# A change to a kernel

A Trainium2 kernel in raw Bass. Each change is traced through the code before it is run; then its result is given, and at the end why.

## The inputs

The reference program's inputs, by name, type and shape:

~~~text
x: float32 [4096, 128]
adj: float32 [4096, 4096]
L0_gnn_W1: float32 [128, 128]
L0_gnn_b1: float32 [128]
L0_gnn_W2: float32 [128, 128]
L0_gnn_b2: float32 [128]
L1_gnn_ff0_w: float32 [2, 128, 128]
L1_gnn_ff1_w: float32 [2, 128, 128]
L1_gnn_attn_w: float32 [2, 256]
L1_gnn_g1: float32 [128]
L1_gnn_b1: float32 [128]
L1_gnn_g2: float32 [128]
L1_gnn_b2: float32 [128]
~~~

## The kernel

This version passes the check below. Parts that the changes do not touch are left out, as marked.

~~~python
from contextlib import ExitStack
import concourse.bass as bass
from concourse import mybir
F32 = mybir.dt.float32
F32R = mybir.dt.float32r
BF16 = mybir.dt.bfloat16
U8 = mybir.dt.uint8
I32 = mybir.dt.int32
ALU = mybir.AluOpType
ACT = mybir.ActivationFunctionType
AX_X = mybir.AxisListType.X
P = 128
GW = 512
BPG = GW // P
JC = 4
RING = 4
MVW = 2 * (P + 1)
WINDOW = 64.0
LN_EPS = 1e-5
TINY = 1e-30
def bcast(column, n):
    return column.unsqueeze(2).broadcast_to([column.shape[0], column.shape[1], n])
def build(nc, t, out):
    N, C = t["x"].shape
    K = t["ff0"].shape[0]
    B = N // P
    NG = N // GW
    NC = B // JC
    NI = B // RING
# ... lines 30 to 32 left out
    with ctx:
        block_scope = ctx
        def sb(name, shape, dtype, scope=None):
            return (scope or block_scope).enter_context(nc.sbuf_tensor(name, shape, dtype))
        def sem(name):
            return block_scope.enter_context(nc.semaphore(name))
        x1 = sb("x1", [P, B, C], F32)
        xnT_acc = sb("xnT_acc", [P, B, C], F32)
        ident = sb("ident", [P, P], F32)
        ident2 = sb("ident2", [P, P], U8)
        zeros = sb("zeros", [P, GW], BF16)
        w1 = sb("w1", [P, C], F32)
        w2 = sb("w2", [P, C], F32)
        b1bc = sb("b1bc", [P, C], F32)
        b2bc = sb("b2bc", [P, C], F32)
# ... lines 48 to 52 left out
        wa = sb("wa", [P, K * 2], F32)
        was = sb("was", [P, P], F32)
        half = sb("half", [P, B], F32)
# ... lines 56 to 63 stand in the diff
        st = sb("st", [P, B, K * 2], F32)
        span = sb("span", [P, 2 * K], F32)
        top = sb("top", [P, 2 * K], F32)
        npass_f = sb("npass_f", [P, 2], F32)
        npass = sb("npass", [P, 1], I32)
        gref = sb("gref", [P, 2], F32)
        uu = sb("uu", [P, B], F32)
        vv = sb("vv", [P, B], F32)
        UU = sb("UU", [P, B], F32)
        VV = sb("VV", [P, B], F32)
        mstar = sb("mstar", [P, B], F32)
        tm = [sb(f"tm{n}", [P, B], F32) for n in range(5)]
        first = ExitStack()
        rowbuf = sb("rowbuf", [P, 2, N], F32, first)
        colbuf = sb("colbuf", [P, RING, N], F32, first)
        xw_g = sb("xw_g", [P, B, C], F32, first)
        mtile = sb("mtile", [P, 2, N], U8, first)
        stat = sb("stat", [P, RING, C], F32, first)
        diag = sb("diag", [P, RING, C], F32, first)
# ... lines 83 to 85 left out
        MV = [sb(f"MV{w}", [P, B, MVW], F32R) for w in range(2)]
# ... lines 87 to 89 left out
        X = sb("X", [P, 2, JC, GW], BF16)
        mring = sb("mring", [P, 2, JC, GW], U8)
        num = sb("num", [P, B, C + 1], F32)
        ev = sb("ev", [P, 2, 2, MVW], F32)
        tbuf = X[:, :, :, :].rearrange("p a b c -> p (a b c)").bitcast(F32).rearrange("p (a n) -> p a n", a=4)
# ... lines 95 to 101 stand in the diff
        mask_loaded = sems("mask_loaded0 mask_loaded1")
        xw_done, xw_ready, rowsum_done, deg_step, deg_ready, pow_ready = sems(
# ... lines 104 to 111 stand in the diff
            "h_done h_ready s_done negs_ready num_zeroed pass_step factors_ready exp_ready")
        prod_ready, hi_ready, mv_ready, x_made, p_made, q_made, bank_done = sems(
# ... lines 114 to 120 stand in the diff
        xnT = xnT_acc[:, :, :].rearrange("p b c -> p (b c)")
        acc = xnT_acc
        prod = [ev[:, w, :, :].rearrange("p a n -> p (a n)")[:, 0:GW] for w in range(2)]
        def block_of(tensor, b):
            return tensor[:, bass.ds(b, 1), :].rearrange("p o n -> p (o n)")
        def dram_block(tensor, b):
            return tensor[bass.ds(b, 1), :, :].rearrange("o p n -> (o p) n")
        def group(k):
# ... lines 129 to 137 stand in the diff
            (attnT[:, :, :], t["attnT"]),
            (x1[:, :, :], t["x"].rearrange("(b p) c -> p b c", p=P)),
# ... lines 140 to 154 stand in the diff
        block = ctx.enter_context(nc.Block())
        @block.sync
        def _(sp):
            with sp.Fori(0, NI) as i:
                for u in range(RING):
# ... lines 160 to 162 left out
                    sp.wait_ge(pe_block, b + 1)
                    sp.dma_start(colbuf[:, u, :], dram_block(adj_cols, b)).then_inc(col_loaded[u], 16)
            with sp.Fori(0, NI) as i:
                for u in range(RING):
                    b = i * RING + u
                    sp.wait_ge(pe_block, b + B + 1)
                    sp.wait_ge(mask_made, b + B + 1)
                    sp.dma_start(colbuf[:, u, :], dram_block(adj_cols, b)).then_inc(col_loaded[u], 16)
# ... lines 171 to 173 left out
            with sp.Fori(0, n * K) as q:
                with sp.Fori(0, NG) as g:
                    for c in range(NC):
                        sp.wait_ge(x_made, (q * GC + g * NC + c + 1) * JC)
                        sp.sem_inc(loads_started, 1)
                        sp.dma_start(mring[:, c % SN, :, :],
                                     mask_dram[bass.ds(g, 1), :, cols(c, JC), :].rearrange("o p b n -> (o p) b n"))\
                            .then_inc(mask_loaded[c % SN], 16)
            for k in range(NG):
                sp.wait_ge(out_ready, k + 1)
                sp.dma_start(out_v[:, group(k), :], acc[:, group(k), :]).then_inc(stored, 16)
            sp.wait_ge(stored, 16 * NG)
        @block.gpsimd
        def _(pool):
            pool.sem_inc(num_added, EV_CREDIT)
            pool.memset(ident[:, :], 0.0).then_inc(ident_ready, 1)
            pool.memset(half[:, :], -0.5).then_inc(ident_ready, 1)
            pool.wait_ge(ident_ready, 2)
            pool.affine_select(out=ident[:, :], in_=ident[:, :], compare_op=ALU.not_equal, fill=1.0, base=0,
# ... lines 193 to 210 stand in the diff
            for head in range(K):
                if head:
                    pool.wait_ge(att_t_done, head * NG)
# ... lines 214 to 219 stand in the diff
                            s = ev[:, ib % SN, 0, :]
                            row = block_of(num, g * BPG + ib)
                            pool.wait_ge(ev_ready, e * 2 + (2 + BANK_CREDIT))
                            pool.tensor_tensor(s, s, ev[:, ib % SN, 1, :], ALU.add).then_inc(add_step, 1)
                            pool.wait_ge(add_step, e * 2 + 1)
                            pool.tensor_tensor(s[:, 0:C + 1], s[:, 0:C + 1], s[:, C + 1:MVW], ALU.add)\
# ... lines 226 to 244 stand in the diff
                act.sem_inc(mask_stored[s], STORE_CREDIT)
            for k in range(NG):
# ... lines 247 to 252 stand in the diff
                    act.wait_ge(hw_done, k - 1)
                act.activation(hT[:, k % SN, :], ps[:, k, :], ACT.Relu).then_inc(hT_ready, 1)
            act.wait_ge(g_ready, NG)
            with act.Fori(0, NI) as i:
                for u in range(RING):
                    b = i * RING + u
                    act.wait_ge(pe_block, b + B + 1)
                    act.activation(stat[:, u, :], block_of(xw_g, b), ACT.Copy).then_inc(g_copied, 1)
                    act.wait_ge(mask_made, b + (1 + MASK_CREDIT))
                    act.dma_start(mask_dram[:, :, bass.ds(b, 1), :].rearrange("g p o n -> p g (o n)"),
# ... lines 263 to 312 stand in the diff
                    act.activation(uu[:, :], tm[0][:, :], ACT.Exp)
                    act.activation(vv[:, :], tm[0][:, :], ACT.Exp, scale=0.01)
                    act.activation(UU[:, :], tm[2][:, :], ACT.Exp)
                    act.activation(VV[:, :], tm[3][:, :], ACT.Exp).then_inc(exp_ready, 1)
                    def high_part(c):
                        for w in range(2):
                            act.wait_ge(prod_ready, q * (2 * NG) + (2 * c + w + 1))
                            act.activation(MV[w][:, group(c), 0:C], prod[w].rearrange("p (b c) -> p b c", c=C), ACT.Copy)\
                                .then_inc(hi_ready, 1)
                    def expand(g, c):
# ... lines 323 to 325 left out
                        act.activation(PQ[:, c % SN, 1, :, :].rearrange("p b n -> p (b n)"),
                                       X[:, c % SN, :, :].rearrange("p b n -> p (b n)"), ACT.Relu,
                                       scale=-1.0, bias=small[:, 8:9]).then_inc(q_made, 1)
                    def scale_sums(g):
                        for ib in range(BPG):
                            gi = q * NG + g
                            act.wait_ge(num_added, gi * BPG + (ib + 1))
                            for w in range(2):
                                act.wait_ge(bank_done, gi * (NC * BANKS) + ((NC - 1) * BANKS + ib * 2 + w + 1 + DONE_CREDIT))
                                act.activation(ev[:, ib % SN, w, :], ps[:, ib * 2 + w, 0:MVW], ACT.Copy,
                                               scale=(UU, VV)[w][:, bass.ds(g * BPG + ib, 1)]).then_inc(ev_ready, 1)
# ... lines 337 to 351 left out
        def _(v):
            steps = [0]
            def step(instruction):
                steps[0] += 1
                instruction.then_inc(dve_step, 1)
                v.wait_ge(dve_step, steps[0])
# ... lines 358 to 367 left out
            with v.Fori(0, NI) as i:
                for u in range(RING):
# ... lines 370 to 384 left out
                    v.tensor_tensor(small[:, 5:6], small[:, 4:5], small[:, 1:2], ALU.mult).then_inc(deg_step, 1)
                    v.wait_ge(deg_step, b * DS + 5)
                    v.wait_ge(pe_block, b + 1)
                    v.tensor_scalar(stat[:, u, :], block_of(xw_g, b), small[:, 4:5], None, ALU.mult)
                    v.tensor_scalar(diag[:, u, :], ident[:, :], small[:, 5:6], None, ALU.mult).then_inc(stat_ready, 1)
            step(v.tensor_tensor(d2_all[:, :], d_all[:, :], d_all[:, :], ALU.mult))
            for k in range(NG):
                v.wait_ge(hw_done, k + 1)
                v.tensor_tensor(xw_g[:, group(k), :], ps[:, k, :].rearrange("p (b c) -> p b c", c=C),
                                bcast(d2_all[:, group(k)], C), ALU.mult).then_inc(g_ready, 1)
            with v.Fori(0, NI) as i:
                for u in range(RING):
                    b = i * RING + u
                    v.wait_ge(col_loaded[u], i * 16 + 16 * (NI + 1))
                    v.wait_ge(mask_stored[u % SN], i * 32 + 16 * (u // SN + 1))
                    v.tensor_scalar(mtile[:, u % SN, :], colbuf[:, u, :], 0.0, 2.0, ALU.is_gt, ALU.mult)\
                        .then_inc(tile_step, 1)
# ... lines 402 to 432 stand in the diff
                last = v.tensor_reduce(span[:, K + head:K + head + 1], st[:, :, 2 * head + 1], AX_X, ALU.min)
            step(last)
            v.tensor_scalar(span[:, K:2 * K], span[:, K:2 * K], -1.0, None, ALU.mult).then_inc(span_ready, 1)
            v.wait_ge(top_ready, 1)
            step(v.tensor_tensor(npass_f[:, :], top[:, 0:K], top[:, K:2 * K], ALU.add))
# ... lines 438 to 484 stand in the diff
                step(v.tensor_copy(gref[:, 0:1], top[:, head:head + 1]))
                if head:
                    step(v.memset(mstar[:, :], 0.0))
                v.wait_ge(num_zeroed, head + 1)
                v.wait_ge(h_ready, (head + 1) * NG)
                v.wait_ge(negs_ready, (head + 1) * NG)
                with v.Fori(n * head, n * (head + 1)) as q:
                    done = [0]
                    def pstep(instruction):
                        done[0] += 1
                        instruction.then_inc(pass_step, 1)
                        v.wait_ge(pass_step, q * PASS_STEPS + done[0])
                    v.wait_ge(num_added, q * (NG * BPG) + EV_CREDIT)
# ... lines 498 to 511 left out
                    pstep(v.tensor_tensor(mstar[:, :], mstar[:, :], tm[3][:, :], ALU.subtract))
                    pstep(v.tensor_tensor(tm[2][:, :], tm[4][:, :], mstar[:, :], ALU.subtract))
# ... lines 514 to 537 stand in the diff
                        v.wait_ge(mask_loaded[s], q * (8 * GC) + g * (8 * NC) + 16 * (c // SN + 1))
                        v.wait_ge(q_made, at + 1)
                        v.wait_ge(p_made, at + 1)
                        for j in range(JC):
                            v.scalar_tensor_tensor(out=X[:, s, j, :], in0=negs[:, bass.ds(g * GW, GW)],
                                                   scalar=st[:, c * JC + j, t_col:t_col + 1], in1=mring[:, s, j, :],
                                                   op0=ALU.is_le, op1=ALU.subtract).then_inc(x_made, 1)
                        v.wait_ge(bank_done, at * BANKS + BANKS)
                        for j in (0, 2):
                            v.wait_ge(x_made, at * JC + (j + 2 + X_CREDIT))
                            last = v.tensor_scalar(PQ[:, s, 0, j:j + 2, :].rearrange("p b n -> p (b n)"),
# ... lines 549 to 565 stand in the diff
            def multiply(*args, **kw):
# ... lines 567 to 572 stand in the diff
                own = ps[:, bass.ds(i, 1), cols(u)].rearrange("p o n -> p (o n)")
                last = multiply(own, stat[:, u, :], ident[:, :], start=False, stop=False)
                if extra:
                    last = multiply(own, b1bc[:, :], diag[:, u, :], start=False, stop=False)
# ... lines 577 to 584 stand in the diff
            pe.wait_ge(zeros_ready, 3)
# ... lines 586 to 598 stand in the diff
                    last = multiply(ps[:, k, cols(ib)], hT[:, k % SN, cols(ib)], w2[:, :], start=True, stop=True)
                last.then_inc(hw_done, 1)
# ... lines 601 to 623 stand in the diff
                last = multiply(ps[:, 0, cols(head, 2)], ff0[:, head, :], attnT[:, head, :], start=True, stop=True)
            last.then_inc(wa_done, 1)
            pe.wait_ge(wa_ready, 1)
            for b in range(B):
# ... lines 628 to 634 stand in the diff
                        pe.wait_ge(ev_ready, n * (head * NG * 8) + BANK_CREDIT)
                    for ib in range(BPG):
                        last = multiply(ps[:, k, cols(ib)], xnT[:, cols(k * BPG + ib)], ff0T[:, head, :],
                                        start=True, stop=True)
                    last.then_inc(h_done, 1)
                pe.wait_ge(was_ready, head + 1)
                for k in range(NG):
                    pe.wait_ge(h_ready, head * NG + k + 1)
# ... lines 643 to 654 stand in the diff
                                ib, w = bank // 2, bank % 2
                                if c == 0:
# ... lines 657 to 662 left out
                if head + 1 < K:
                    head_start(head + 1)
# ... lines 665 to 671 stand in the diff
                            last = pe.transpose(ps[:, 2 * (k % 4), cols(ib)], num[:, k * BPG + ib, 0:C], ident[:, :])
                        last.then_inc(att_t_done, 1)
                    if k:
                        m = head * NG + k - 1
                        pe.wait_ge(att_t_ready, m + 1)
                        if k > 4:
                            pe.wait_ge(y_read, 2 * (m - 4) + 2)
# ... lines 679 to 681 left out
                        last.then_inc(y_done, 1)
                if head + 1 < K:
                    pe.wait_ge(y_read, 2 * (head + 1) * NG)
# ... lines 685 to 707 left out
~~~

## The check

Each version is built for the chip and then run in the instruction-level simulator with its race detector on. The run must end, and the outputs must be finite and agree with the reference within bounds. A version can fail by a data race, a semaphore race, a deadlock, NaN or inf, wrong values, a read of memory that it has not written, or a refusal by the build. The simulator fills memory that was never written with NaN and refuses most reads of bytes that still belong to an earlier tile. The race detector takes semaphore waits and drains, with what follows from them, as order. Queue order serves between TensorE's matmuls and transposes, except in the row-tile case below; on another engine it does not order a compute instruction's write after an earlier compute instruction's read, whatever the distance. It also counts as data races, when nothing orders them, two engines on one PSUM bank and 32-partition quadrant, reads included; two matmuls from different row tiles of one tiling mode into one bank and quadrant; and two Pool instructions in which different Q7 cores both read or both write the same 16 partitions, the cores being counted from each operand's start partition. A wait on an engine's compute instruction covers its earlier compute instructions. Most reads of SBUF or PSUM bytes last written under another tensor's name are refused, padding included.

## Change 1, to the kernel above

~~~diff
--- before.py
+++ after.py
@@ -56,8 +56,8 @@
         d_all = sb("d_all", [P, B], F32)
         d2_all = sb("d2_all", [P, B], F32)
         small = sb("small", [P, 16], F32)
-        bn = sb("bn", [P, B, 6], F32)
-        mv = sb("mv", [P, B, 2], F32)
+        bn = sb("bn", [P, 2, B, 6], F32)
+        mv = sb("mv", [P, 2, B, 2], F32)
         rstd = sb("rstd", [P, B], F32)
         r2 = sb("r2", [P, B], F32)
         shift = sb("shift", [P, B], F32)
@@ -95,7 +95,8 @@
         ps = ctx.enter_context(nc.psum_tensor("ps", [P, 8, GW], F32))
         def sems(names):
             return [sem(name) for name in names.split()]
-        consts, ident_ready, zeros_ready, xb2_ready = sems("consts ident_ready zeros_ready xb2_ready")
+        xT_loaded = [sem(f"xT_loaded{k}") for k in range(NG)]
+        first_loaded, consts, ident_ready, zeros_ready, xb2_ready = sems("first_loaded consts ident_ready zeros_ready xb2_ready")
         row_loaded = sems("row_loaded0 row_loaded1")
         col_loaded = [sem(f"col_loaded{s}") for s in range(RING)]
         mask_stored = sems("mask_stored0 mask_stored1")
@@ -104,8 +105,8 @@
             "xw_done xw_ready rowsum_done deg_step deg_ready pow_ready")
         stat_ready, pe_block, agg_done, hT_ready, hw_done, g_ready, g_copied, mask_made, tile_step = sems(
             "stat_ready pe_block agg_done hT_ready hw_done g_ready g_copied mask_made tile_step")
-        dve_step, accT_ready, tr_done, var_ready, rstd_ready, shift_ready, xn_ready, xnt_done, xnT_ready = sems(
-            "dve_step accT_ready tr_done var_ready rstd_ready shift_ready xn_ready xnt_done xnT_ready")
+        dve_step, accT_ready, tr_done, shift_ready, xn_ready, xnt_done, xnT_ready = sems(
+            "dve_step accT_ready tr_done shift_ready xn_ready xnt_done xnT_ready")
         wa_done, wa_ready, st_done, st_ready, span_ready, top_ready, npass_ready, was_ready = sems(
             "wa_done wa_ready st_done st_ready span_ready top_ready npass_ready was_ready")
         h_done, h_ready, s_done, negs_ready, num_zeroed, pass_step, factors_ready, exp_ready = sems(
@@ -114,7 +115,12 @@
             "prod_ready hi_ready mv_ready x_made p_made q_made bank_done")
         ev_ready, num_added, add_step, att_ready, att_t_done, att_t_ready, y_done, y_read, elu_used, out_ready, stored, loads_started = sems(
             "ev_ready num_added add_step att_ready att_t_done att_t_ready y_done y_read elu_used out_ready stored loads_started")
-        last_var_ready, last_rstd_ready = sems("last_var_ready last_rstd_ready")
+        LAST = K + 1
+        rows_ready, stats_ready, moments_ready, scale_ready = (
+            [sem(f"{what}{z}") for z in range(K + 2)]
+            for what in ("rows_ready", "stats_ready", "moments_ready", "scale_ready"))
+        x1_ready, r2_ready, weights_ready, elu_ready, acc_added, pool_step, cols_ready = sems(
+            "x1_ready r2_ready weights_ready elu_ready acc_added pool_step cols_ready")
         adj_rows = t["adj"].rearrange("(b p) n -> b p n", p=P)
         adj_cols = t["adjT"].rearrange("(b p) n -> b p n", p=P)
         out_v = out.rearrange("(b p) c -> p b c", p=P)
@@ -129,9 +135,9 @@
             return slice(k * BPG, (k + 1) * BPG)
         def cols(k, n=P):
             return slice(k * n, (k + 1) * n)
+        FIRST = [(w1[:, :], t["W1"]), (b1bc[:, :], t["b1"].partition_broadcast(P))]
         CONSTS = [
-            (xnT, t["xT"]), (w1[:, :], t["W1"]), (w2[:, :], t["W2"]),
-            (b1bc[:, :], t["b1"].partition_broadcast(P)), (b2bc[:, :], t["b2"].partition_broadcast(P)),
+            (w2[:, :], t["W2"]), (b2bc[:, :], t["b2"].partition_broadcast(P)),
             (ff0[:, :, :], t["ff0"].rearrange("k o i -> o k i")),
             (ff0T[:, :, :], t["ff0T"].rearrange("k i o -> i k o")),
             (ff1T[:, :, :], t["ff1T"].rearrange("k i o -> i k o")),
@@ -140,15 +146,19 @@
         ] + [(vec[:, m:m + 1], t[name].rearrange("(p o) -> p o", o=1))
              for m, name in enumerate(("ln1_g", "ln1_b", "ln2_g", "ln2_b"))]
         ALL_CONSTS = 16 * len(CONSTS)
+        ALL_FIRST = 16 * len(FIRST)
         ROW_CREDIT, COL_CREDIT, X_CREDIT, PQ_CREDIT, BANK_CREDIT, EV_CREDIT = 2, RING, 2 * JC, 2, 2 * BPG, 2
         STORE_CREDIT = 16
         MASK_CREDIT = B + COL_CREDIT
         BANKS = 2 * BPG
         DONE_CREDIT = 2 * BANKS
         GC = NG * NC
-        PASS_STEPS = 18
+        PASS_STEPS = 16
         SN = 2
         MAX_PASSES = 1 << 12
+        STATS, MOMENTS, SHIFT, ELU = 1, 2, 3, 6
+        END = ELU + 1 + MOMENTS + 1 + 1
+        TURN = SHIFT + 1
         def passes(eng):
             eng.wait_ge(npass_ready, 1)
             return eng.value_load(npass[0:1, 0:1], min_val=1, max_val=MAX_PASSES)
@@ -193,18 +203,30 @@
                                pattern=[[-1, P]], channel_multiplier=1).then_inc(ident_ready, 1)
             pool.wait_ge(ident_ready, 3)
             pool.tensor_scalar(ident2[:, :], ident[:, :], 2.0, 0.0, ALU.mult, ALU.add).then_inc(ident_ready, 1)
+            with pool.Fori(0, B) as b:
+                pool.wait_ge(deg_ready, b + 1)
+                pool.tensor_tensor(small[:, 3:4], small[:, 1:2], half[:, 0:1], ALU.pow).then_inc(pow_ready, 1)
             pool.wait_ge(consts, ALL_CONSTS)
             pool.tensor_tensor(x1[:, :, :], x1[:, :, :], b2bc[:, :].unsqueeze(1).broadcast_to([P, B, C]), ALU.add)\
                 .then_inc(xb2_ready, 1)
-            with pool.Fori(0, B) as b:
-                pool.wait_ge(deg_ready, b + 1)
-                pool.tensor_tensor(small[:, 3:4], small[:, 1:2], half[:, 0:1], ALU.pow).then_inc(pow_ready, 1)
-            for k in range(NG):
-                pool.wait_ge(var_ready, 2 * k + 1)
-                pool.tensor_tensor(rstd[:, group(k)], rstd[:, group(k)], half[:, group(k)], ALU.pow)\
-                    .then_inc(rstd_ready, 1)
-                pool.wait_ge(var_ready, 2 * k + 2)
-                pool.tensor_tensor(r2[:, group(k)], r2[:, group(k)], half[:, group(k)], ALU.pow).then_inc(rstd_ready, 1)
+            done = [0]
+            def pstep(instruction):
+                done[0] += 1
+                instruction.then_inc(pool_step, 1)
+                pool.wait_ge(pool_step, done[0])
+            def norm_scale(z, k, scale):
+                pool.wait_ge(moments_ready[z], k + 1)
+                pstep(pool.tensor_scalar(scale[:, group(k)], mv[:, z // LAST, group(k), 1], LN_EPS, 1.0, ALU.add, ALU.mult))
+                pool.tensor_tensor(scale[:, group(k)], scale[:, group(k)], half[:, group(k)], ALU.pow)\
+                    .then_inc(scale_ready[z], 1)
+            for k in range(NG):
+                norm_scale(0, k, rstd)
+                pool.wait_ge(scale_ready[0], k + 1)
+                r = r2[:, group(k)]
+                pstep(pool.tensor_tensor(r, rstd[:, group(k)], rstd[:, group(k)], ALU.mult))
+                pstep(pool.tensor_tensor(r, r, mv[:, 0, group(k), 1], ALU.mult))
+                pstep(pool.tensor_scalar(r, r, LN_EPS, 1.0, ALU.add, ALU.mult))
+                pool.tensor_tensor(r, r, half[:, group(k)], ALU.pow).then_inc(r2_ready, 1)
             pool.wait_ge(span_ready, 1)
             pool.partition_all_reduce(top[:, :], span[:, :], P, bass.bass_isa.ReduceOp.max).then_inc(top_ready, 1)
             n = passes(pool)
@@ -214,6 +236,24 @@
                 pool.memset(num[:, :, :], 0.0).then_inc(num_zeroed, 1)
                 pool.wait_ge(num_zeroed, head + 1)
                 with pool.Fori(n * head, n * (head + 1)) as q:
+                    def product(c):
+                        if c:
+                            pool.wait_ge(mv_ready, q * (2 * NG) + 2 * c)
+                        for w, f in enumerate((uu, vv)):
+                            pool.tensor_tensor(prod[w].rearrange("p (b c) -> p b c", c=C), h[:, group(c), :],
+                                               bcast(f[:, group(c)], C), ALU.mult).then_inc(prod_ready, 1)
+                    def low_part(c):
+                        for w in range(2):
+                            pool.wait_ge(hi_ready, q * (2 * NG) + (2 * c + w + 1))
+                            pool.tensor_tensor(MV[w][:, group(c), C + 1:MVW - 1],
+                                               prod[w].rearrange("p (b c) -> p b c", c=C),
+                                               MV[w][:, group(c), 0:C].bitcast(F32), ALU.subtract).then_inc(mv_ready, 1)
+                    pool.wait_ge(weights_ready, q + 1)
+                    product(0)
+                    for c in range(NC):
+                        low_part(c)
+                        if c + 1 < NC:
+                            product(c + 1)
                     with pool.Fori(0, NG) as g:
                         for ib in range(BPG):
                             e = (q * NG + g) * BPG + ib
@@ -226,19 +266,26 @@
                                 .then_inc(add_step, 1)
                             pool.wait_ge(add_step, e * 2 + 2)
                             pool.tensor_tensor(row, row, s[:, 0:C + 1], ALU.add).then_inc(num_added, 1)
-                for k in range(NG + 1):
-                    if k < NG:
-                        pool.wait_ge(var_ready, (2 + head) * NG + k + 1)
-                        pool.tensor_tensor(rstd[:, group(k)], rstd[:, group(k)], half[:, group(k)], ALU.pow)\
-                            .then_inc(rstd_ready, 1)
-                    if k and head == K - 1:
-                        pool.wait_ge(last_var_ready, k)
-                        pool.tensor_tensor(r2[:, group(k - 1)], r2[:, group(k - 1)], half[:, group(k - 1)], ALU.pow)\
-                            .then_inc(last_rstd_ready, 1)
+                for i in range(NG + END):
+                    k = i - MOMENTS
+                    if 0 <= k < NG:
+                        norm_scale(1 + head, k, rstd)
+                    k = i - ELU
+                    if 0 <= k < NG:
+                        m = head * NG + k
+                        base = (x1 if head == 0 else acc)[:, group(k), :].rearrange("p b c -> p (b c)")
+                        pool.wait_ge(elu_ready, m + 1)
+                        pool.tensor_tensor(acc[:, group(k), :].rearrange("p b c -> p (b c)"), base, tbuf[:, 2 + k % SN, :],
+                                           ALU.add).then_inc(acc_added, 1)
+                    k = i - ELU - 1 - MOMENTS
+                    if 0 <= k < NG and head == K - 1:
+                        norm_scale(LAST, k, r2)
         @block.scalar
         def _(act):
-            for dst, src in CONSTS:
-                act.dma_start(dst, src).then_inc(consts, 16)
+            for dst, src in FIRST:
+                act.dma_start(dst, src).then_inc(first_loaded, 16)
+            for k in range(NG):
+                act.dma_start(xnT[:, cols(k, GW)], t["xT"][:, cols(k, GW)]).then_inc(xT_loaded[k], 16)
             act.sem_inc(q_made, PQ_CREDIT)
             act.sem_inc(ev_ready, BANK_CREDIT)
             for s in range(SN):
@@ -247,6 +294,8 @@
                 act.wait_ge(xw_done, k + 1)
                 act.activation(xw_g[:, group(k), :].rearrange("p b c -> p (b c)"), ps[:, k, :], ACT.Copy)\
                     .then_inc(xw_ready, 1)
+            for dst, src in CONSTS:
+                act.dma_start(dst, src).then_inc(consts, 16)
             for k in range(NG):
                 act.wait_ge(agg_done, k + 1)
                 if k >= SN:
@@ -263,50 +312,57 @@
                                   mtile[:, u % SN, :].rearrange("p (g n) -> p g n", n=GW))\
                         .then_inc(mask_stored[u % SN], 16)
             def xnT_group(k):
-                act.wait_ge(shift_ready, k + 1)
+                act.wait_ge(x1_ready, k + 1)
+                act.wait_ge(r2_ready, k + 1)
                 for b in range(k * BPG, (k + 1) * BPG):
-                    act.activation(h[:, b, :], x1[:, b, :], ACT.Identity, scale=r2[:, b:b + 1], bias=shift[:, b:b + 1])\
-                        .then_inc(xn_ready, 1)
+                    act.activation(h[:, b, :], x1[:, b, :], ACT.Copy, scale=r2[:, b:b + 1]).then_inc(xn_ready, 1)
                 act.wait_ge(xnt_done, k + 1)
                 act.activation(xnT[:, cols(k, GW)], ps[:, k, :], ACT.Identity,
                                scale=vec[:, 0:1], bias=vec[:, 1:2]).then_inc(xnT_ready, 1)
-            for k in range(NG + 1):
+            for k in range(NG + TURN):
                 if k < NG:
                     act.wait_ge(agg_done, NG + k + 1)
                     if k >= SN:
                         act.wait_ge(tr_done, k - 1)
                     act.activation(hT[:, k % SN, :], ps[:, k, :], ACT.Copy).then_inc(accT_ready, 1)
-                if k:
-                    xnT_group(k - 1)
+                if k >= TURN:
+                    xnT_group(k - TURN)
             act.wait_ge(wa_done, 1)
             act.activation(wa[:, :], ps[:, 0, 0:2 * K], ACT.Copy).then_inc(wa_ready, 1)
             act.wait_ge(st_done, 1)
             act.activation(st[:, :, :].rearrange("p b k -> p (b k)"), ps[:, 1, 0:B * 2 * K], ACT.Copy)\
                 .then_inc(st_ready, 1)
-            n = passes(act)
             def head_start(head):
-                for k in range(NG):
-                    act.wait_ge(h_done, head * NG + k + 1)
-                    act.activation(h[:, group(k), :].rearrange("p b c -> p (b c)"), ps[:, k, :], ACT.Copy)\
-                        .then_inc(h_ready, 1)
                 for k in range(NG):
                     act.wait_ge(s_done, head * NG + k + 1)
                     act.activation(negs[:, cols(k, GW)], ps[:, k, :], ACT.Copy, scale=-1.0).then_inc(negs_ready, 1)
             def head_end(head):
-                for k in range(NG + 1):
-                    if k < NG:
-                        act.wait_ge(att_t_done, head * NG + k + 1)
+                for i in range(NG + END):
+                    k = i - SHIFT
+                    if 0 <= k < NG:
+                        act.wait_ge(shift_ready, head * NG + k + 1)
+                        for b in range(k * BPG, (k + 1) * BPG):
+                            act.activation(num[:, b, 0:C], num[:, b, 0:C], ACT.Identity, scale=rstd[:, b:b + 1],
+                                           bias=shift[:, b:b + 1]).then_inc(att_ready, 1)
+                    k = i - SHIFT - 1
+                    if 0 <= k < NG:
+                        m = head * NG + k
+                        act.wait_ge(att_t_done, m + 1)
+                        if k >= SN:
+                            act.wait_ge(y_done, m - 1)
                         act.activation(tbuf[:, k % SN, :], ps[:, 2 * (k % 4), :], ACT.Identity,
                                        scale=vec[:, 2:3], bias=vec[:, 3:4]).then_inc(att_t_ready, 1)
-                    if k:
-                        m = head * NG + k - 1
+                    k = i - SHIFT - 2
+                    if 0 <= k < NG:
+                        m = head * NG + k
                         act.wait_ge(y_done, m + 1)
-                        if m:
-                            act.wait_ge(elu_used, m)
-                        y = ps[:, 2 * ((k - 1) % 4) + 1, :]
-                        act.activation(tbuf[:, 2, :], y, ACT.Exp).then_inc(y_read, 1)
-                        act.activation(tbuf[:, 3, :], y, ACT.Relu).then_inc(y_read, 1)
+                        if k >= SN:
+                            act.wait_ge(acc_added, m - 1)
+                        y = ps[:, 2 * (k % 4) + 1, :]
+                        act.activation(tbuf[:, 2 + k % SN, :], y, ACT.Exp).then_inc(y_read, 1)
+                        act.activation(prod[k % SN], y, ACT.Relu, scale=1.0 / K).then_inc(y_read, 1)
             head_start(0)
+            n = passes(act)
             for head in range(K):
                 with act.Fori(n * head, n * (head + 1)) as q:
                     act.wait_ge(factors_ready, q + 1)
@@ -402,31 +458,38 @@
                     v.wait_ge(tile_step, b + 1)
                     own = mtile[:, u % SN, bass.ds(b * P, P)]
                     v.tensor_tensor(own, own, ident2[:, :], ALU.max).then_inc(mask_made, 1)
-            def norm(k, source, scale, ready=var_ready):
+            def stats(z, k, source):
+                v.wait_ge(rows_ready[z], k + 1)
                 for b in range(k * BPG, (k + 1) * BPG):
-                    last = v.bn_stats(bn[:, b, :], source(b))
-                step(last)
+                    last = v.bn_stats(bn[:, z // LAST, b, :], source(b))
+                last.then_inc(stats_ready[z], 1)
+            def moments(z, k):
+                v.wait_ge(stats_ready[z], k + 1)
                 for b in range(k * BPG, (k + 1) * BPG):
-                    last = v.bn_aggr(mv[:, b, :], bn[:, b, :])
-                step(last)
-                v.tensor_scalar(scale[:, group(k)], mv[:, group(k), 1], LN_EPS, None, ALU.add).then_inc(ready, 1)
+                    last = v.bn_aggr(mv[:, z // LAST, b, :], bn[:, z // LAST, b, :])
+                last.then_inc(moments_ready[z], 1)
+            def apply(z, k, rows, scale):
+                v.wait_ge(scale_ready[z], k + 1)
+                for b in range(k * BPG, (k + 1) * BPG):
+                    last = v.tensor_scalar(rows[:, b, :], rows[:, b, :], mv[:, z // LAST, b, 0:1], scale[:, b:b + 1],
+                                           ALU.subtract, ALU.mult)
+                return last
             v.wait_ge(xb2_ready, 1)
-            for k in range(NG):
-                v.wait_ge(tr_done, k + 1)
-                for b in range(k * BPG, (k + 1) * BPG):
-                    last = v.scalar_tensor_tensor(out=x1[:, b, :], in0=ps[:, k, cols(b % BPG)], scalar=d_all[:, b:b + 1],
-                                                  in1=x1[:, b, :], op0=ALU.mult, op1=ALU.add)
-                step(last)
-                norm(k, lambda b: x1[:, b, :], rstd)
-                v.wait_ge(rstd_ready, 2 * k + 1)
-                for b in range(k * BPG, (k + 1) * BPG):
-                    last = v.tensor_scalar(x1[:, b, :], x1[:, b, :], mv[:, b, 0:1], rstd[:, b:b + 1],
-                                           ALU.subtract, ALU.mult)
-                step(last)
-                norm(k, lambda b: x1[:, b, :], r2)
-                v.wait_ge(rstd_ready, 2 * k + 2)
-                v.scalar_tensor_tensor(out=shift[:, group(k)], in0=mv[:, group(k), 0], scalar=-1.0, in1=r2[:, group(k)],
-                                       op0=ALU.mult, op1=ALU.mult).then_inc(shift_ready, 1)
+            for i in range(NG + 3):
+                k = i
+                if k < NG:
+                    v.wait_ge(tr_done, k + 1)
+                    for b in range(k * BPG, (k + 1) * BPG):
+                        last = v.scalar_tensor_tensor(out=x1[:, b, :], in0=ps[:, k, cols(b % BPG)],
+                                                      scalar=d_all[:, b:b + 1], in1=x1[:, b, :],
+                                                      op0=ALU.mult, op1=ALU.add)
+                    last.then_inc(rows_ready[0], 1)
+                if 0 <= i - STATS < NG:
+                    stats(0, i - STATS, lambda b: x1[:, b, :])
+                if 0 <= i - MOMENTS < NG:
+                    moments(0, i - MOMENTS)
+                if 0 <= i - SHIFT < NG:
+                    apply(0, i - SHIFT, x1, rstd).then_inc(x1_ready, 1)
             v.wait_ge(st_ready, 1)
             for head in range(K):
                 v.tensor_reduce(span[:, head:head + 1], st[:, :, 2 * head + 1], AX_X, ALU.max)
@@ -438,47 +501,57 @@
             step(v.tensor_reduce(small[:, 6:7], npass_f[:, :], AX_X, ALU.max))
             step(v.tensor_scalar(small[:, 7:8], small[:, 6:7], 1.0 / WINDOW, 1.1, ALU.mult, ALU.add))
             v.tensor_copy(npass[:, :], small[:, 7:8]).then_inc(npass_ready, 1)
-            n = passes(v)
             def source_column(head):
                 if head:
                     v.wait_ge(s_done, head * NG)
                 v.tensor_copy(was[:, :], wa[:, 2 * head:2 * head + 1].broadcast_to([P, P])).then_inc(was_ready, 1)
+            def head_start(head):
+                for k in range(NG):
+                    v.wait_ge(h_done, head * NG + k + 1)
+                    v.tensor_copy(h[:, group(k), :].rearrange("p b c -> p (b c)"), ps[:, k, :]).then_inc(h_ready, 1)
             def head_end(head):
+                z = 1 + head
                 v.wait_ge(num_added, n * ((head + 1) * NG * BPG) + EV_CREDIT)
-                v.tensor_copy(tm[0][:, :], num[:, :, C]).then_inc(dve_step, 1)
-                steps[0] += 1
-                v.wait_ge(dve_step, steps[0])
-                step(v.reciprocal(tm[1][:, :], tm[0][:, :]))
-                for k in range(NG + 1):
+                step(v.reciprocal(tm[1][:, :], num[:, :, C]))
+                for i in range(NG + END):
+                    k = i
                     if k < NG:
                         for b in range(k * BPG, (k + 1) * BPG):
-                            last = v.scalar_tensor_tensor(out=num[:, b, 0:C], in0=num[:, b, 0:C], scalar=tm[1][:, b:b + 1],
-                                                          in1=x1[:, b, :], op0=ALU.mult, op1=ALU.add)
-                        step(last)
-                        norm(k, lambda b: num[:, b, 0:C], rstd)
-                        v.wait_ge(rstd_ready, (2 + head) * NG + k + 1)
-                        for b in range(k * BPG, (k + 1) * BPG):
-                            last = v.tensor_scalar(num[:, b, 0:C], num[:, b, 0:C], mv[:, b, 0:1], rstd[:, b:b + 1],
-                                                   ALU.subtract, ALU.mult)
-                        last.then_inc(att_ready, 1)
-                    if k:
-                        m = head * NG + k - 1
-                        acc_k = acc[:, group(k - 1), :].rearrange("p b c -> p (b c)")
-                        base = (x1 if head == 0 else acc)[:, group(k - 1), :].rearrange("p b c -> p (b c)")
-                        v.wait_ge(y_read, 2 * m + 2)
-                        step(v.tensor_scalar(tbuf[:, 2, :], tbuf[:, 2, :], 1.0, -1.0, ALU.min, ALU.add))
-                        step(v.tensor_tensor(tbuf[:, 2, :], tbuf[:, 2, :], tbuf[:, 3, :], ALU.add))
-                        v.scalar_tensor_tensor(out=acc_k, in0=tbuf[:, 2, :], scalar=1.0 / K, in1=base,
-                                               op0=ALU.mult, op1=ALU.add).then_inc(elu_used, 1)
-                        if head == K - 1:
-                            v.wait_ge(elu_used, m + 1)
-                            norm(k - 1, lambda b: acc[:, b, :], r2, last_var_ready)
-                            v.wait_ge(last_rstd_ready, k)
-                            for b in range((k - 1) * BPG, k * BPG):
-                                last = v.tensor_scalar(acc[:, b, :], acc[:, b, :], mv[:, b, 0:1], r2[:, b:b + 1],
-                                                       ALU.subtract, ALU.mult)
-                            last.then_inc(out_ready, 1)
+                            last = v.scalar_tensor_tensor(out=num[:, b, 0:C], in0=num[:, b, 0:C],
+                                                          scalar=tm[1][:, b:b + 1], in1=x1[:, b, :],
+                                                          op0=ALU.mult, op1=ALU.add)
+                        last.then_inc(rows_ready[z], 1)
+                    if 0 <= i - STATS < NG:
+                        stats(z, i - STATS, lambda b: num[:, b, 0:C])
+                    if 0 <= i - MOMENTS < NG:
+                        moments(z, i - MOMENTS)
+                    k = i - SHIFT
+                    if 0 <= k < NG:
+                        v.wait_ge(scale_ready[z], k + 1)
+                        v.scalar_tensor_tensor(out=shift[:, group(k)], in0=mv[:, 0, group(k), 0], scalar=-1.0,
+                                               in1=rstd[:, group(k)], op0=ALU.mult, op1=ALU.mult)\
+                            .then_inc(shift_ready, 1)
+                    k = i - ELU
+                    if 0 <= k < NG:
+                        e = tbuf[:, 2 + k % SN, :]
+                        v.wait_ge(y_read, 2 * (head * NG + k) + 2)
+                        step(v.tensor_scalar(e, e, 1.0, 1.0 / K, ALU.min, ALU.mult))
+                        v.scalar_tensor_tensor(out=e, in0=e, scalar=-1.0 / K, in1=prod[k % SN],
+                                               op0=ALU.add, op1=ALU.add).then_inc(elu_ready, 1)
+                    if head == K - 1:
+                        k = i - ELU - 1
+                        if 0 <= k < NG:
+                            v.wait_ge(acc_added, head * NG + k + 1)
+                            for b in range(k * BPG, (k + 1) * BPG):
+                                last = v.bn_stats(bn[:, 1, b, :], acc[:, b, :])
+                            last.then_inc(stats_ready[LAST], 1)
+                        if 0 <= k - 1 < NG:
+                            moments(LAST, k - 1)
+                        if 0 <= k - 2 < NG:
+                            apply(LAST, k - 2, acc, r2).then_inc(out_ready, 1)
             source_column(0)
+            head_start(0)
+            n = passes(v)
             v.wait_ge(zeros_ready, 3)
             for head in range(K):
                 t_col = 2 * head + 1
@@ -514,24 +587,15 @@
                     v.scalar_tensor_tensor(out=tm[3][:, :], in0=tm[4][:, :], scalar=0.01, in1=mstar[:, :],
                                            op0=ALU.mult, op1=ALU.subtract).then_inc(factors_ready, 1)
                     v.wait_ge(exp_ready, q + 1)
+                    pstep(v.tensor_tensor(uu[:, :], uu[:, :], tm[1][:, :], ALU.mult))
+                    v.tensor_tensor(vv[:, :], vv[:, :], tm[1][:, :], ALU.mult).then_inc(weights_ready, 1)
+                    v.wait_ge(weights_ready, q + 1)
                     for w, f in enumerate((uu, vv)):
                         low = MV[w][:, :, MVW - 1]
-                        pstep(v.tensor_tensor(f[:, :], f[:, :], tm[1][:, :], ALU.mult))
                         pstep(v.tensor_copy(MV[w][:, :, C], f[:, :]))
                         pstep(v.tensor_tensor(low, f[:, :], MV[w][:, :, C].bitcast(F32), ALU.subtract))
-                    pstep(v.tensor_copy(gref[:, 0:1], gref[:, 1:2]))
+                    v.tensor_copy(gref[:, 0:1], gref[:, 1:2]).then_inc(cols_ready, 1)
                     assert done[0] == PASS_STEPS
-                    def product(c):
-                        if c:
-                            v.wait_ge(mv_ready, q * (2 * NG) + 2 * c)
-                        for w, f in enumerate((uu, vv)):
-                            v.tensor_tensor(prod[w].rearrange("p (b c) -> p b c", c=C), h[:, group(c), :],
-                                            bcast(f[:, group(c)], C), ALU.mult).then_inc(prod_ready, 1)
-                    def low_part(c):
-                        for w in range(2):
-                            v.wait_ge(hi_ready, q * (2 * NG) + (2 * c + w + 1))
-                            v.tensor_tensor(MV[w][:, group(c), C + 1:MVW - 1], prod[w].rearrange("p (b c) -> p b c", c=C),
-                                            MV[w][:, group(c), 0:C].bitcast(F32), ALU.subtract).then_inc(mv_ready, 1)
                     def chunk(g, c):
                         at = q * GC + g * NC + c
                         s = c % SN
@@ -549,17 +613,12 @@
                                                    X[:, s, j:j + 2, :].rearrange("p b n -> p (b n)"),
                                                    -1.0, None, ALU.is_equal)
                         last.then_inc(p_made, 1)
-                    product(0)
-                    for c in range(NC):
-                        low_part(c)
-                        if c + 1 < NC:
-                            product(c + 1)
-                        chunk(0, c)
-                    with v.Fori(1, NG) as g:
+                    with v.Fori(0, NG) as g:
                         for c in range(NC):
                             chunk(g, c)
                 if head + 1 < K:
                     source_column(head + 1)
+                    head_start(head + 1)
                 head_end(head)
         @block.tensor
         def _(pe):
@@ -567,6 +626,16 @@
                 return pe.matmul(*args, skip_group_check=True, **kw)
             def zero_banks(start, stop, k):
                 return multiply(ps[:, k, :], zeros[:, 0:P], zeros[:, :], start=start, stop=stop)
+            def aggregate_last(extra):
+                u = RING - 1
+                own = ps[:, NG - 1, cols(u)]
+                multiply(own, stat[:, u, :], ident[:, :], start=False, stop=False)
+                if extra:
+                    multiply(own, b1bc[:, :], diag[:, u, :], start=False, stop=False)
+                for k in range(NG):
+                    last = multiply(ps[:, k, :], stat[:, u, :], colbuf[:, u, cols(k, GW)], start=False, stop=k < NG - 1)
+                    last.then_inc(agg_done if k < NG - 1 else pe_block, 1)
+                multiply(ps[:, NG - 1, 0:2], zeros[:, 0:P], zeros[:, 0:2], start=False, stop=True).then_inc(agg_done, 1)
             def aggregate(i, u, extra):
                 for k in range(NG):
                     multiply(ps[:, k, :], stat[:, u, :], colbuf[:, u, cols(k, GW)], start=False, stop=False)
@@ -577,8 +646,9 @@
                 last.then_inc(pe_block, 1)
             pe.sem_inc(pe_block, COL_CREDIT)
             pe.sem_inc(bank_done, DONE_CREDIT)
-            pe.wait_ge(consts, ALL_CONSTS)
-            for k in range(NG):
+            pe.wait_ge(first_loaded, ALL_FIRST)
+            for k in range(NG):
+                pe.wait_ge(xT_loaded[k], 16)
                 for b in range(k * BPG, (k + 1) * BPG):
                     last = multiply(ps[:, k, cols(b % BPG)], xnT[:, cols(b)], w1[:, :], start=True, stop=True)
                 last.then_inc(xw_done, 1)
@@ -586,13 +656,18 @@
             for k in range(NG):
                 pe.wait_ge(xw_ready, k + 1)
                 zero_banks(True, False, k)
-            with pe.Fori(0, NI) as i:
+            with pe.Fori(0, NI - 1) as i:
                 for u in range(RING):
                     pe.wait_ge(col_loaded[u], i * 16 + 16)
                     pe.wait_ge(stat_ready, i * RING + (u + 1))
                     aggregate(i, u, True)
-            for k in range(NG):
-                zero_banks(False, True, k).then_inc(agg_done, 1)
+            for u in range(RING):
+                pe.wait_ge(col_loaded[u], NI * 16)
+                pe.wait_ge(stat_ready, (NI - 1) * RING + (u + 1))
+                if u < RING - 1:
+                    aggregate(NI - 1, u, True)
+            aggregate_last(True)
+            pe.wait_ge(consts, ALL_CONSTS)
             for k in range(NG):
                 pe.wait_ge(hT_ready, k + 1)
                 for ib in range(BPG):
@@ -601,23 +676,32 @@
             for k in range(NG):
                 pe.wait_ge(g_ready, k + 1)
                 zero_banks(True, False, k)
-            with pe.Fori(0, NI) as i:
+            with pe.Fori(0, NI - 1) as i:
                 for u in range(RING):
                     pe.wait_ge(col_loaded[u], i * 16 + 16 * (NI + 1))
                     pe.wait_ge(g_copied, i * RING + (u + 1))
                     aggregate(i, u, False)
-            for k in range(NG):
-                zero_banks(False, True, k).then_inc(agg_done, 1)
-            for k in range(NG + 1):
+            for u in range(RING):
+                pe.wait_ge(col_loaded[u], 2 * NI * 16)
+                pe.wait_ge(g_copied, (NI - 1) * RING + (u + 1))
+            for u in range(RING):
+                multiply(ps[:, NG - 1, cols(u)], stat[:, u, :], ident[:, :], start=False, stop=False)
+            for k in range(NG):
+                for u in range(RING):
+                    last = multiply(ps[:, k, :], stat[:, u, :], colbuf[:, u, cols(k, GW)],
+                                    start=False, stop=u == RING - 1)
+                last.then_inc(agg_done, 1)
+            for k in range(NG + TURN):
                 if k < NG:
                     pe.wait_ge(accT_ready, k + 1)
                     for ib in range(BPG):
                         last = pe.transpose(ps[:, k, cols(ib)], hT[:, k % SN, cols(ib)], ident[:, :])
                     last.then_inc(tr_done, 1)
-                if k:
-                    pe.wait_ge(xn_ready, k * BPG)
+                if k >= TURN:
+                    m = k - TURN
+                    pe.wait_ge(xn_ready, (m + 1) * BPG)
                     for ib in range(BPG):
-                        last = pe.transpose(ps[:, k - 1, cols(ib)], h[:, (k - 1) * BPG + ib, :], ident[:, :])
+                        last = pe.transpose(ps[:, m, cols(ib)], h[:, m * BPG + ib, :], ident[:, :])
                     last.then_inc(xnt_done, 1)
             pe.wait_ge(xnT_ready, NG)
             for head in range(K):
@@ -628,7 +712,6 @@
                 last = multiply(ps[:, 1, cols(b, 2 * K)], xnT[:, cols(b)], wa[:, :], start=True, stop=True)
             last.then_inc(st_done, 1)
             pe.wait_ge(st_ready, 1)
-            n = passes(pe)
             def head_start(head):
                 for k in range(NG):
                     if head:
@@ -643,12 +726,15 @@
                     multiply(ps[:, k, :], was[:, :], xnT[:, cols(k, GW)], start=True, stop=True).then_inc(s_done, 1)
                 pe.wait_ge(negs_ready, (head + 1) * NG)
             head_start(0)
+            n = passes(pe)
             for head in range(K):
                 with pe.Fori(n * head, n * (head + 1)) as q:
                     with pe.Fori(0, NG) as g:
                         for c in range(NC):
                             at = q * GC + g * NC + c
                             pe.wait_ge(mv_ready, q * (2 * NG) + (2 * c + 2))
+                            if c == 0:
+                                pe.wait_ge(cols_ready, q + 1)
                             pe.wait_ge(p_made, at + (1 + PQ_CREDIT))
                             pe.wait_ge(q_made, at + (1 + PQ_CREDIT))
                             for bank in range(BANKS):
@@ -665,7 +751,7 @@
                 for k in range(NG + 1):
                     if k < NG:
                         m = head * NG + k
-                        pe.wait_ge(att_ready, m + 1)
+                        pe.wait_ge(att_ready, (m + 1) * BPG)
                         if k >= 4:
                             pe.wait_ge(att_t_ready, m - 3)
                         for ib in range(BPG):
~~~

### Trace

1. The diff in order.
 - `bn`, `mv` gain a dimension of 2.
 - Semaphores: new `xT_loaded[k]`, `first_loaded`, four families over `K + 2` values, `x1_ready`, `r2_ready`, `weights_ready`, `elu_ready`, `acc_added`, `pool_step`, `cols_ready`; `var_ready`, `rstd_ready` and their last versions go.
 - `CONSTS` splits into `FIRST`, per-group xT loads and the rest; `PASS_STEPS` is 16; stage offsets appear.
 - Pool: `deg` loop first, `norm_scale`, r2 chain, `product`/`low_part`, ELU add into `acc`.
 - Act: late constants, `xnT_group` with Copy, `h` copies removed, scaling of `num` with `att_ready`, double-buffered `tbuf` and `prod`.
 - DVE: staged norms, `h` copies, reordered factors, one loop over g.
 - PE: `aggregate_last`, unrolled last trips, `TURN` lag, `cols_ready`, `att_ready` times `BPG`.

2. Loads. PE waits `first_loaded` 32 (two DMAs, full count) and `xT_loaded[k]` 16 before reading w1 and group k. b1bc is in `FIRST`. w2 is read after `pe.wait_ge(consts, ALL_CONSTS)`. Could the late issue form a cycle? Act issues after `xw_ready`, which needs only PE's xw products, so no. `x1` and b2bc reach Pool through `consts`, DVE through `xb2_ready`; `vec` reaches Act through `x1_ready`. Closed.

3. Phase 1 aggregation. NI = NG, because RING = BPG = 4. Blocks 0 to B-2 each increment `pe_block` in `aggregate`, and block B-1 once on its bank NG-1 product. With credit 4 this gives B+4. The phase-2 load of slot 3, block 3, waits B+4, so the last colbuf read is complete; the later tiny product reads only zeros. `agg_done` gets NG-1 plus 1. The own-block product for bank NG-1 precedes its last product. Act reads bank k while PE is on k+1. Is bank NG-1 closed over two columns harmful? The added value is zero, earlier products cover the bank, `multiply` issues every one of these products with `skip_group_check=True`, and on hardware a synchronised read of a partial sum is allowed by the Trainium skill's PSUM page.

4. Phase 2 adds B-4 increments: total 2B. The largest waits in SP and Act are `b + B + 1` = 2B, which is met exactly. PE waits `2 * NI * 16` per slot, the full count of 2·NI loads. All four own products and every bank's four products are issued; `agg_done` reaches 2·NG. Closed.

5. First norm pipeline. DVE at i: rows i, stats i-1, moments i-2, apply i-3. Act at k = 4 waits `x1_ready` 1, which comes from DVE i = 3, needing `tr_done` 4; PE issues that at its k = 3, from Act's k = 3. Act k = 4 copies first, and PE k = 4 waits `xn_ready` 4 after its transposes. Last trip k = NG+3 handles group NG-1, DVE's last i is NG+2. Pool's `norm_scale(0, k)` waits only moments, and its in-place steps each wait `pool_step`. Its new operands are SBUF only, as an engine without PSUM requires. The bank written again by the second transpose was read by DVE before `rows_ready`, hence before `x1_ready`. Closed.

6. Dropping the shift: after the first norm the mean is near zero and variance is var·rstd². The code computes `(var*rstd*rstd + eps)^-0.5`, so Copy with scale r2 gives the same value to rounding.

7. `h` on DVE. PE writes bank k, `h_done`; DVE copies, `h_ready`; only then does PE write s into bank k. For head 1, could DVE overwrite `h` while Pool's `product` reads it? PE's `ev_ready` wait covers all passes; those evictions follow `bank_done`, which follows `mv_ready`, which Pool sets after its last product. Ordered. `passes(...)` moved behind `head_start(0)`; npass was issued by DVE before it, so no cycle.

8. Pass body. Steps removed from `pstep`: one factor multiply now on `weights_ready`, and gref on `cols_ready`. The old multiplies, copies, differences and gref make 7; now 1+4 = 5, so 18 - 2 = 16. Pool waits `weights_ready` q+1 before reading uu, vv. Prod: `product(0)`, Act `hi_ready` 1 and 2, Pool low parts give `mv_ready` 2, `product(1)` waits 2. Last, c = NG-1, gives 2·NG. Is prod, a view of `ev`, overwritten by Act's evictions too early? The credit lets `num_added` pass, but `bank_done` of chunk NC-1 needs `mv_ready` 2·NC. Ordered.

9. MV columns 128 and 257 are written by DVE while Act and Pool write 0:128 and 129:257; bytes disjoint. PE waits both semaphores. The next pass's writers follow DVE's `num_added` wait, so PE has finished. The gref copy is no longer waited on directly: the next `num_added` wait follows PE's `cols_ready` wait, so it is covered.

10. Chunk cycle? DVE's chunk c waits `bank_done` of chunk c-2, which needs low_part(c-2), which needs Act's high_part(c-2). Act's interleaving stands in left-out lines; Pool itself waits nothing from the chunks, so the dependency only became looser than the old DVE order.

11. Head end. DVE at i: rows i, stats i-1, moments i-2, shift i-3, ELU i-6, last norm i-7, i-8, i-9. Shift i-3 needs Pool trip i-1. Act trip j scales j-3 (DVE trip j), tbuf j-4, y j-5. PE's k = j-4 transposes, then y j-5, matching. ELU i-6 needs Act trip i-1. Act's y at k waits `acc_added` m-1, group k-2's add, from Pool trip k+4; Act is on trip k+5. Last norm i-7 needs Pool trip i-1. Apply i-9 needs Pool trip i, whose earlier waits are DVE stages already issued in trip i. Final stage for NG-1 is at NG+8, inside NG+11. No cycle.

12. Buffers there. tbuf[0..1] reuse waits `y_done` m-1; tbuf[2..3] and prod wait `acc_added`. Could head 1's X writes hit Pool's last tbuf read? DVE waits `num_zeroed` 2, a later Pool instruction, so that read is covered. Could the memset of `num` overtake Act's in-place scaling? It waits `att_t_done`, which follows `att_ready` 4(m+1). Act scales after `shift_ready`, behind the stats reads. acc aliases xnT, but PE's `head_start(1)` reads precede the y products leading to `elu_ready`; the two-column top/npass views fit K = 2.

13. ELU: min(e,1)/K - 1/K + relu(y)/K is right. The last norm uses bn/mv slot 1 (z // 3 = 1), apart from z = 2. r2 was last read by Act long before. rstd for z = 2 follows a whole set of passes after Act's reads.

14. Growth is 32 bytes times B in `bn` and `mv`, about 1 KiB at B = 32; several allocations are left out, so the total cannot be formed. Semaphores printed come to roughly a hundred, below the 256 on the core, of which some are reserved.

15. No step leaves a fault. The riskiest new access is Pool's write of prod over `ev` and its read of `h`, closed by `pool.wait_ge(weights_ready, q + 1)` and by PE's `ev_ready` wait before the next head. The remaining doubt is in unseen lines and space. The forecast is that the version passes.

Verdict before the run: it passes the check (chance of passing: 82 in 100).

### Result

The version passed the check.

## Why change 1 passed

A near version deadlocked:

~~~text
DeadlockException: Deadlock detected!
simulate(): machine quiescent with 64 timeline(s) still parked — deadlock:
  core 0 I-1104: parked on SemWait { wait: SyncWait { sync_type: semaphore, id: 196, ant_name: Some("x1_ready"), wait_mode: sem_ge_imm, wait_value: Some(1), wait_reg: None }, receive_overhead_ns: 4 }
  core 0 I-156: parked on SemWait { wait: SyncWait { sync_type: semaphore, id: 151, ant_name: Some("npass_ready"), wait_mode: sem_ge_imm, wait_value: Some(1), wait_reg: None }, receive_overhead_ns: 0 }
[cut]
~~~

From that version to this one:

~~~diff
--- before.py
+++ after.py
@@ -159,4 +159,5 @@
         STATS, MOMENTS, SHIFT, ELU = 1, 2, 3, 6
         END = ELU + 1 + MOMENTS + 1 + 1
+        TURN = SHIFT + 1
         def passes(eng):
             eng.wait_ge(npass_ready, 1)
@@ -319,5 +320,5 @@
                 act.activation(xnT[:, cols(k, GW)], ps[:, k, :], ACT.Identity,
                                scale=vec[:, 0:1], bias=vec[:, 1:2]).then_inc(xnT_ready, 1)
-            for k in range(NG + 1):
+            for k in range(NG + TURN):
                 if k < NG:
                     act.wait_ge(agg_done, NG + k + 1)
@@ -325,6 +326,6 @@
                         act.wait_ge(tr_done, k - 1)
                     act.activation(hT[:, k % SN, :], ps[:, k, :], ACT.Copy).then_inc(accT_ready, 1)
-                if k:
-                    xnT_group(k - 1)
+                if k >= TURN:
+                    xnT_group(k - TURN)
             act.wait_ge(wa_done, 1)
             act.activation(wa[:, :], ps[:, 0, 0:2 * K], ACT.Copy).then_inc(wa_ready, 1)
@@ -691,5 +692,5 @@
                                     start=False, stop=u == RING - 1)
                 last.then_inc(agg_done, 1)
-            for k in range(NG + 1):
+            for k in range(NG + TURN):
                 if k < NG:
                     pe.wait_ge(accT_ready, k + 1)
@@ -697,8 +698,9 @@
                         last = pe.transpose(ps[:, k, cols(ib)], hT[:, k % SN, cols(ib)], ident[:, :])
                     last.then_inc(tr_done, 1)
-                if k:
-                    pe.wait_ge(xn_ready, k * BPG)
+                if k >= TURN:
+                    m = k - TURN
+                    pe.wait_ge(xn_ready, (m + 1) * BPG)
                     for ib in range(BPG):
-                        last = pe.transpose(ps[:, k - 1, cols(ib)], h[:, (k - 1) * BPG + ib, :], ident[:, :])
+                        last = pe.transpose(ps[:, m, cols(ib)], h[:, m * BPG + ib, :], ident[:, :])
                     last.then_inc(xnt_done, 1)
             pe.wait_ge(xnT_ready, NG)
~~~

The place most easily broken is the first norm, where Act and PE both feed DVE's staged loop and wait for its result. DVE sets `x1_ready` for group 0 only at i = 3, since `SHIFT` is 3. At that i it has already passed `v.wait_ge(tr_done, k + 1)` with value 4. That transpose needs Act's fourth `accT_ready`.

In the near version Act at k = 1 issues its second `accT_ready`, then enters `xnT_group(0)` and waits `x1_ready` 1. PE at k = 1 issues the second `tr_done` and waits for `xn_ready`. DVE stops at i = 2, wanting `tr_done` 3. The message's `x1_ready` wait with value 1 is Act's, since only `xnT_group` waits on that semaphore; the `npass_ready` wait is a downstream effect.

`TURN = SHIFT + 1`, used in both loops, starts group 0 at k = 4, after the fourth copy and the fourth transpose. In general Act's turn k needs DVE's i = k - 1, hence `tr_done` k, already issued at PE's k - 1. By this count a lag of 3 would also do, because copy and transpose come first in a turn; not run. The deciding rule comes from the code: each engine's stream stops at an unmet wait. The message confirms it.

On a chip. No chip run of this version is shown, and a pass in the simulator leaves that open.

The trace in hindsight. The forecast was right. Step 5 decided it: `x1_ready` 1 from DVE i = 3, `tr_done` 4 from PE's k = 3, and Act's turn at k = 4 all recount correctly, and this is the chain on which the near version stopped. Steps 3 and 4 recount to B + 4 and 2B, step 8 to 16, and step 11 to a last stage at NG + 8 within NG + 11 trips. Step 15 named Pool's writes of `prod` as riskiest, while the near run points to the lag in step 5. Step 10 rested partly on left-out lines for Act's interleaving, and step 14 left the space total open; the pass settles both for this build and simulation.

To carry over. When a norm loop is split into stages on one engine, recount how many producer turns its first output now needs, and check that every producing engine issues them before its own first wait on that output.
